# A change to a kernel

A Trainium2 kernel in raw Bass. Each change is traced through the code before it is run; then its result is given, and at the end why.

## The inputs

From the reference program:

~~~python
kernel_name = 'mk_gps_d2_gnn_r8_1b6e70'
~~~

The reference program's inputs, by name, type and shape:

~~~text
x: float32 [2500, 256]
src: int32 [42500]
dst: int32 [42500]
edge_type_8: int32 [42500]
L0_gnn_basis: float32 [4, 256, 256]
L0_gnn_comp: float32 [8, 4]
L0_gnn_loop_weight: float32 [256, 256]
L0_gnn_bias_param: float32 [256]
L0_mix_Wqkv: float32 [768, 256]
L0_mix_bqkv: float32 [768]
L0_mix_Wproj: float32 [256, 256]
L0_mix_bproj: float32 [256]
L0_mix_temperature: float32 [1, 8, 1, 1]
L0_ffn_gate_w: float32 [256, 8]
L0_ffn_gate_b: float32 [8]
L0_ffn_W1: float32 [8, 256, 512]
L0_ffn_b1: float32 [8, 512]
L0_ffn_W2: float32 [8, 512, 256]
L0_ffn_b2: float32 [8, 256]
L1_gnn_W: float32 [8, 256, 64]
L1_gnn_a: float32 [8, 128]
L1_gnn_Wo: float32 [512, 256]
L1_gnn_bo: float32 [256]
L1_mix_Wq: float32 [256, 256]
L1_mix_Wkv: float32 [512, 256]
L1_mix_Wproj: float32 [256, 256]
L1_mix_bproj: float32 [256]
L1_ffn_Wr: float32 [256, 8]
L1_ffn_br: float32 [8]
L1_ffn_W1: float32 [8, 256, 256]
L1_ffn_b1: float32 [8, 256]
L1_ffn_g1: float32 [8, 256]
L1_ffn_be1: float32 [8, 256]
L1_ffn_m1: float32 [8, 256]
L1_ffn_v1: float32 [8, 256]
L1_ffn_W2: float32 [8, 256, 256]
L1_ffn_b2: float32 [8, 256]
L1_ffn_g2: float32 [8, 256]
L1_ffn_be2: float32 [8, 256]
L1_ffn_m2: float32 [8, 256]
L1_ffn_v2: float32 [8, 256]
L1_ffn_Wo: float32 [8, 256, 256]
L1_ffn_bo: float32 [8, 256]
~~~

## The kernel

This version passes the check below. Parts that the changes do not touch are left out, as marked.

~~~python
from contextlib import ExitStack, contextmanager
import concourse.bass as bass
from concourse import mybir
F32 = mybir.dt.float32
F16 = mybir.dt.float16
I32 = mybir.dt.int32
ALU = mybir.AluOpType
ACT = mybir.ActivationFunctionType
AX = mybir.AxisListType.X
ds = bass.ds
P = 128
N = 2500
T = -(-N // P)
NP = T * P
LAST = N - (T - 1) * P
D = 256
K = D // P
E = 42500
EP, EC = 125, 340
assert EP * EC == E
# ... lines 21 to 27 stand in the diff
DH = D // H
SUP = 2
UN = 6
BATCH = 4
NBATCH = -(-((E + T * (P - 1)) // P) // BATCH)
NSLOT = NBATCH * BATCH
PAIRED = (-(-E // P) - T) // BATCH
NSINGLE = NBATCH - PAIRED
SINGLE_AT = [4 + (NBATCH // NSINGLE) * i for i in range(NSINGLE)]
# ... lines 37 to 50 left out
        self.eng, self.sem, self.base, self.k = eng, sem, 0, 0
    def inc(self, ins):
        ins.then_inc(self.sem, 1)
        self.k += 1
# ... lines 55 to 64 left out
        self.base, self.k = start + n * per, 0
def hold(eng, sem, value, held):
    eng.wait_ge(sem, value)
    eng.sem_inc(held, 1)
class Store:
    pass
def tensors(nc, ctx):
    def sb(name, shape, dt=F32):
        return ctx.enter_context(nc.sbuf_tensor(name, shape, dt))
    def ps(name, shape, dt=F32):
        return ctx.enter_context(nc.psum_tensor(name, shape, dt))
    sems = []
    def sem(name):
        sems.append(nc.alloc_semaphore(name))
        return sems[-1]
# ... lines 80 to 84 left out
def layernorm_stats(dve, link, st, stats, mean, var, taken=False):
# ... lines 86 to 95 left out
    link(dve.scalar_tensor_tensor(out=s[:, :, 3], in0=s[:, :, 0], scalar=0.25, in1=s[:, :, 0], op0=ALU.mult, op1=ALU.mult))
# ... lines 97 to 100 left out
CQ = T - 1
PREFIX_AT = 3
TILES_AT = 5
# ... lines 104 to 109 stand in the diff
        dst_i = sb("dst_i", [EP, EC], I32)
        src_i = sb("src_i", [EP, EC], I32)
        et_i = sb("et_i", [EP, EC], I32)
        e_a = sb("e_a", [EP, EC])
        e_i = sb("e_i", [EP, EC], I32)
        e_tile = sb("e_tile", [EP, EC], F16)
        rec_f = sb("rec_f", [EP, EC])
        wide_hot = sb("wide_hot", [EP, max(T * EC, 2 * PC * NSLOT)], F16)
        hot = wide_hot[:, 0:T * EC].rearrange("p (t c) -> p t c", t=T)
# ... lines 119 to 128 stand in the diff
        pos = sb("pos", [EP, EC])
        col_at = sb("col_at", [EP, CQ + SPREAD], F16)
        before = sb("before", [P, P], F16)
# ... lines 132 to 135 left out
        odd_i = sb("odd_i", [SPREAD, 1], I32)
# ... lines 137 to 143 left out
        cell = sb("cell", [P, GC], I32)
# ... lines 145 to 154 left out
        base = sb("base", [SPREAD, 1])
# ... lines 156 to 201 left out
        made = sem("made")
        consts = sem("consts")
# ... lines 204 to 206 left out
        dv = sem("dv")
# ... lines 208 to 231 left out
        h_copied = sem("h_copied")
        h_stored = [sem(f"h_stored{u}") for u in range(2)]
        hot_ready = sem("hot_ready")
# ... lines 235 to 241 stand in the diff
        @block.sync
        def _(sp):
            def load_x(g):
# ... lines 245 to 259 left out
            sp.dma_start(st.x[0:LAST, (T - 1) * D:T * D], io["x"][(T - 1) * P:N, :]).then_inc(x_in[NG - 1], 16)
# ... lines 261 to 267 left out
            sp.dma_start(st.slot_table, v_f[:, :]).then_inc(table_cleared, 16)
# ... lines 269 to 287 left out
        def _(pool):
            pool.memset(st.x[:, (T - 1) * D:T * D], 0.0).then_inc(x_cleared, 1)
            pool.memset(st.ident[:, :], 0.0).then_inc(made, 1)
            pool.memset(before[:, :], 1.0).then_inc(made, 1)
            pool.memset(tiles_before[:, :], 1.0).then_inc(made, 1)
            pool.memset(st.rowmask[:, :], 1.0).then_inc(made, 1)
            pool.memset(spread_t[:, :], 0.0).then_inc(made, 1)
            pool.memset(col_at[:, :], 0.0).then_inc(made, 1)
            pool.memset(pairs_to[:, :], 1.0).then_inc(made, 1)
            pool.memset(odds_before[:, 0:32], 0.0).then_inc(consts, 1)
            pool.memset(odds_before[:, 32:], 1.0).then_inc(made, 1)
            pool.memset(last_tile[:, :], 0.0).then_inc(made, 1)
            pool.wait_ge(made, 9)
            pool.affine_select(out=st.ident[:, :], in_=st.ident[:, :], compare_op=ALU.not_equal, fill=1.0,
                               base=0, pattern=[[-1, P]], channel_multiplier=1).then_inc(consts, 1)
            pool.affine_select(out=spread_t[:, :], in_=spread_t[:, :], compare_op=ALU.not_equal, fill=1.0,
                               base=0, pattern=[[-1, T]], channel_multiplier=1).then_inc(made, 1)
            pool.wait_ge(made, 10)
# ... lines 306 to 308 left out
            pool.memset(col_at[:, CQ:CQ + 1], 1.0).then_inc(consts, 1)
            pool.memset(col_at[:, CQ + 32:CQ + 33], 1.0).then_inc(consts, 1)
            pool.affine_select(out=before[:, :], in_=before[:, :], compare_op=ALU.is_gt, fill=0.0,
                               base=0, pattern=[[1, P]], channel_multiplier=-1).then_inc(made, 1)
            pool.affine_select(out=tiles_before[:, 0:32], in_=tiles_before[:, 0:32], compare_op=ALU.is_gt, fill=0.0,
                               base=0, pattern=[[1, 32]], channel_multiplier=-1).then_inc(consts, 1)
            pool.affine_select(out=tiles_before[:, 32:], in_=tiles_before[:, 32:], compare_op=ALU.is_gt, fill=0.0,
                               base=0, pattern=[[1, SPREAD - 32]], channel_multiplier=-1).then_inc(consts, 1)
            pool.wait_ge(made, 11)
            pool.affine_select(out=before[:, :], in_=before[:, :], compare_op=ALU.not_equal, fill=MARK,
                               base=0, pattern=[[-1, P]], channel_multiplier=1).then_inc(consts, 1)
            pool.iota(st.iota_s[:, :], pattern=[[1, NSLOT]], base=0, channel_multiplier=0, allow_small_or_imprecise_dtypes=True).then_inc(consts, 1)
            pool.memset(ones_e[:, :], 1.0).then_inc(consts, 1)
            pool.affine_select(out=st.rowmask[:, :], in_=st.rowmask[:, :], compare_op=ALU.is_gt, fill=0.0,
                               base=LAST, pattern=[[0, 1]], channel_multiplier=-1).then_inc(consts, 1)
            pool.iota(st.iota[:, :], pattern=[[1, P]], base=0, channel_multiplier=0, allow_small_or_imprecise_dtypes=True).then_inc(consts, 1)
            pool.memset(st.dloc[:, NSLOT:], -1.0).then_inc(consts, 1)
            pool.memset(st.row_src[:, NSLOT:], 0).then_inc(consts, 1)
            pool.memset(st.tile_of[:, NSLOT:], 0).then_inc(consts, 1)
            pool.affine_select(out=pairs_to[:, 0:32], in_=pairs_to[:, 0:32], compare_op=ALU.is_gt, fill=0.0,
                               base=1, pattern=[[1, 32]], channel_multiplier=-1).then_inc(consts, 1)
            pool.affine_select(out=odds_before[:, 32:], in_=odds_before[:, 32:], compare_op=ALU.is_gt, fill=0.0,
                               base=0, pattern=[[1, SPREAD - 32]], channel_multiplier=-1).then_inc(consts, 1)
# ... lines 332 to 337 stand in the diff
                pool.indirect_dma_start(st.slot_cells, bass.IndirectOffsetOnAxis(ap=dst_i[:, at:at + 1], axis=0),
                                        rec_f[:, at:at + 1], None).then_inc(scattered[n % 4], 16)
            pool.wait_ge(b_in, 32)
            for t in range(T):
# ... lines 342 to 356 left out
                part = qk_t[:, :, t * DH:(t + 1) * DH]
                pool.tensor_tensor(part, part, b_qk[:, :].rearrange("p (g e) -> p g e", g=2 * H), ALU.add).then_inc(qk_added, 1)
# ... lines 359 to 363 left out
            for c in range(GC):
                n = min(P, NSLOT - c * P)
                pool.indirect_dma_start(table[0:n, c], None, st.slot_rows,
                                        bass.IndirectOffsetOnAxis(ap=cell[0:n, c:c + 1], axis=0)).then_inc(table_in, 16)
        @block.vector
        def _(dve):
            link = Link(dve, dv)
            dve.memset(zero[:, :], 0.0).then_inc(zeroed, 1)
            dve.memset(v_f[:, :], 0.0).then_inc(zeroed, 1)
            dve.wait_ge(spread_made, 1)
            dve.tensor_copy(spread[:, :, :], spread_t[:, :].unsqueeze(2).broadcast_to([SPREAD, T, EP])).then_inc(spread_copied, 1)
            def norm(lo, hi):
# ... lines 376 to 381 left out
                dve.wait_ge(dv, link.base + link.k)
# ... lines 383 to 389 left out
                dve.sem_inc(var_ready, 1)
            def scaled(lo, hi, n):
                dve.wait_ge(sd_ready, n)
                link(dve.reciprocal(rstd[:, lo:hi], sd[:, lo:hi]))
                dve.sem_inc(rstd_ready, 1)
# ... lines 395 to 415 left out
            dve.wait_ge(consts, NCONST)
# ... lines 417 to 425 left out
            dve.sem_inc(need_ready, 1)
# ... lines 427 to 434 left out
            dve.wait_ge(dv, link.base + link.k)
# ... lines 436 to 438 left out
            dve.sem_inc(start_ready, 1)
# ... lines 440 to 449 left out
            dve.sem_inc(map_ready, 1)
            dve.wait_ge(basis_in, 16 * (NB + 2))
            dve.wait_ge(b_in, 32)
            for t in range(T):
# ... lines 454 to 458 left out
                dve.wait_ge(dv, link.base + link.k)
                dve.sem_inc(slots_taken, 1)
# ... lines 461 to 469 left out
            dve.sem_inc(idx_ready, 1)
            for t in range(LATE, T):
# ... lines 472 to 475 left out
                part = qk_t[:, :, t * DH:(t + 1) * DH]
                dve.tensor_tensor(part, p_qk[:, t % 2].rearrange("p (g e) -> p g e", g=2 * H),
                                  b_qk[:, :].rearrange("p (g e) -> p g e", g=2 * H), ALU.add).then_inc(qk_summed, 1)
            dve.sem_inc(w_rel_ready, 1)
# ... lines 480 to 484 left out
            dve.wait_ge(dv, link.base + link.k)
            link(dve.tensor_scalar(begun[:, :], column[0:T, :], cum[0:T, 0:1], None, ALU.is_ge))
            dve.sem_inc(begun_ready, 1)
# ... lines 488 to 499 left out
            def squares(t):
# ... lines 501 to 504 left out
                part = qk_t[:, :, t * DH:(t + 1) * DH]
                link(dve.tensor_tensor(sq_t, part, part, ALU.mult))
                link(dve.tensor_reduce(st.nrm[:, :].rearrange("p (g t) -> p g t", g=2 * H)[:, :, t:t + 1], sq_t, AX, ALU.add))
            def lengths():
# ... lines 509 to 511 left out
                dve.sem_inc(ss_ready, 1)
                scale = float(DH) ** 0.25
                link.inc(dve.memset(cvec[:, 0:H], scale))
                link.inc(dve.memset(cvec[:, H:], 1.0))
                link.inc(dve.memset(gvec[:, H:], scale))
                link(dve.tensor_scalar(gvec[:, 0:H], st.temp[:, :], scale * scale, None, ALU.mult))
            def factors():
                dve.wait_ge(nrm_ready, 1)
                nrm3 = st.nrm[:, :].rearrange("p (g t) -> p g t", g=2 * H)
                link(dve.tensor_tensor(nrm3, nrm3, cvec[:, :].unsqueeze(2).broadcast_to([P, 2 * H, T]), ALU.mult))
# ... lines 522 to 529 stand in the diff
                if t == 3:
                    dve.wait_ge(tiles_found, 1)
                    link(dve.tensor_scalar(st.tile_of[:, 0:NSLOT], p_x[0:1, 1, 0:NSLOT], -1.0, None, ALU.add))
                if t == SQ_AT - 1:
# ... lines 534 to 536 left out
            dve.wait_ge(table_cleared, 16)
            dve.wait_ge(rec_ready, 1)
            link(dve.tensor_scalar(v_f[:, :], p_rec[0][:, 0:NSLOT], 2048.0, -1.0, ALU.mult, ALU.add))
# ... lines 540 to 553 stand in the diff
                act.wait_ge(var_ready, n)
                nc.scalar.activation(sd[:, lo:hi], sd[:, lo:hi], ACT.Sqrt).then_inc(sd_ready, 1)
            def turned(t):
# ... lines 557 to 569 left out
            def scaled(t):
                act.wait_ge(centered, t + 1)
                nc.scalar.activation(xn[:, t % 3], xn[:, t % 3], ACT.Copy, scale=rstd[:, t:t + 1]).then_inc(xn_ready, 1)
# ... lines 573 to 608 left out
        def _(pe):
            pe.wait_ge(consts, 1)
# ... lines 611 to 617 left out
            def count():
                pe.wait_ge(consts, NCONST)
# ... lines 620 to 688 left out
            for t in range(T):
# ... lines 690 to 699 left out
                for j in range(PC):
# ... lines 701 to 710 left out
            for c in range(GC):
                n = min(P, NSLOT - c * P)
                last = pe.transpose(p_x[:, 0, c * P:c * P + n], table[0:n, c], st.ident[0:n, 0:n])
# ... lines 714 to 726 stand in the diff
    with ExitStack() as ctx:
        sb, ps, sem = tensors(nc, ctx)
        rows = sb("rows", [P, RING, BATCH, D])
        oh = sb("oh", [P, RING, BATCH, P])
        kx = sb("kx", [P, 3, 2, 2, FL])
        kf = sb("kf", [P, 3, 2, 2, FQ])
        kvT = sb("kvT", [P, FQ + FL])
        kvs = sb("kvs", [P, CH, P])
        cst = sb("cst", [P, 1])
        w_f = sb("w_f", [P, CH])
# ... lines 737 to 756 stand in the diff
        kf_used = sem("kf_used")
        kvT_ready = sem("kvT_ready")
        kv_turned = sem("kv_turned")
# ... lines 760 to 799 left out
        def _(pool):
            for s in range(NBATCH):
# ... lines 802 to 804 left out
                for j in range(BATCH):
                    at = FIRST_COLUMN[s] + j
                    pool.indirect_dma_start(rows[:, r, j], None, st.h_rows,
                                            bass.IndirectOffsetOnAxis(ap=st.row_rel[:, at:at + 1], axis=0)).then_inc(gathered[r], 16)
        @block.vector
        def _(dve):
            link = Link(dve, dv)
            q_h = st.qk[:, 0:H * T * DH].rearrange("p (h t e) -> p h t e", h=H, t=T)
# ... lines 813 to 842 stand in the diff
                                  ALU.is_equal).then_inc(oh_ready, 1)
            def tiles_of(s):
                if not s:
                    return None
                step = 1 if s - 1 in SINGLE_AT else SUP
                first = FIRST_COLUMN[s - 1]
                return [dve.value_load(st.tile_of[0:1, k:k + 1], min_val=0, max_val=T - 1) for k in range(first, first + BATCH, step)]
# ... lines 850 to 880 left out
            def key_features(n):
# ... lines 882 to 889 left out
                dve.tensor_tensor(kf[:, n % 3].rearrange("p i t (j e) -> p (i t) j e", e=DH),
                                  pair[:, :, 0:DH].unsqueeze(2).broadcast_to([P, 4, SHIFTS, DH]), shifts, ALU.mult).then_inc(kf_ready, 1)
                dve.tensor_tensor(pair[:, :, DH:DH + DH // 2], pair[:, :, 0:DH // 2], mate[:, :, 0:DH // 2],
                                  ALU.mult).then_inc(kf_ready, 1)
            def fold(p):
                dve.wait_ge(kv_turned, p + 1)
                if p:
                    dve.wait_ge(y_done, CH * BL * p)
                dve.tensor_tensor(kvs[:, 0:CH - 1], p_y[:, :].rearrange("p (c n) -> p c n", n=P),
                                  w_f[:, 0:CH - 1].unsqueeze(2).broadcast_to([P, CH - 1, P]), ALU.mult).then_inc(kvs_ready, 1)
                m = FL - 1
                dve.tensor_scalar(kvs[0:m, CH - 1], p_kv[0:m, 0:P], w_f[0:m, CH - 1:CH], None, ALU.mult).then_inc(kvs_ready, 1)
                if p:
                    dve.wait_ge(y_copied, BL * p)
                dve.tensor_scalar(cst[:, :], kvT[:, FQ + FL - 1:], scale ** 4 / N, None, ALU.mult).then_inc(kvs_ready, 1)
            def part_of(q):
                return slice(2 * (q // BL), 2 * (q // BL) + 2), slice(4 * (q % BL), 4 * (q % BL) + 4)
            def query(q):
                h, t = part_of(q)
                if q >= 2:
                    dve.wait_ge(q3_ready, q - 1)
                dve.tensor_tensor(qn[:, q % 2], q_h[:, h, t], nrm_q[:, h, t].unsqueeze(3).broadcast_to([P, 2, 4, DH]),
                                  ALU.mult).then_inc(qn_ready, 1)
            def query_rest(q):
                dve.wait_ge(hi_ready, q + 1)
                dve.wait_ge(qn_ready, q + 1)
                dve.tensor_tensor(qn[:, q % 2], qn[:, q % 2], q3[:, q % 2, :, :, 0], ALU.subtract).then_inc(rest_ready, 1)
            def query_low(q):
                dve.wait_ge(mid_ready, q + 1)
                dve.wait_ge(rest_ready, q + 1)
                dve.tensor_tensor(q3[:, q % 2, :, :, 2], qn[:, q % 2], q3[:, q % 2, :, :, 1], ALU.subtract).then_inc(q3_ready, 1)
            def query_features(q, c, i):
                n = CH * q + c
# ... lines 923 to 927 left out
            def divide(q):
# ... lines 929 to 931 left out
                y = p_kv[:, :].rearrange("p (t i e) -> p i t e", t=4, i=2)
                if q:
                    dve.wait_ge(y_used, q)
# ... lines 935 to 948 stand in the diff
                if p:
                    s = kv_batch(p, SEAM)
                    sums(s, tiles_of(s))
# ... lines 952 to 957 stand in the diff
                    if m + 1 < HG:
                        keys(HG * p + m + 1)
# ... lines 960 to 965 stand in the diff
                for g in range(BL):
                    q = BL * p + g
                    for c in range(CH):
# ... lines 969 to 976 left out
                        if q + 2 < NB20:
                            if c == 2:
                                query(q + 2)
                            if c == 3:
                                query_rest(q + 2)
# ... lines 982 to 999 left out
        def _(act):
            def spread_keys(n):
                act.wait_ge(kn_ready, n + 1)
                if n >= HG and n % HG < 2:
                    act.wait_ge(f_ready, 2 * CH * BL * (n // HG))
# ... lines 1005 to 1010 left out
            def take_kv(p):
                act.wait_ge(kf_used, HG * (p + 1))
                if p:
                    act.wait_ge(kvs_ready, 3 * p)
                for i in range(2):
                    r = slice(64 * i, 64 * i + DH + 1)
                    nc.scalar.copy(kvT[r, 0:FQ], p_kv[r, :]).then_inc(kvT_ready, 1)
                    nc.scalar.copy(kvT[r, FQ:], p_y[r, 0:FL]).then_inc(kvT_ready, 1)
            def high(q):
                act.wait_ge(qn_ready, q + 1)
                nc.scalar.copy(q3[:, q % 2, :, :, 0], qn[:, q % 2]).then_inc(hi_ready, 1)
            def middle(q):
                act.wait_ge(rest_ready, q + 1)
                nc.scalar.copy(q3[:, q % 2, :, :, 1], qn[:, q % 2]).then_inc(mid_ready, 1)
            def take_q(q):
                act.wait_ge(q_turned, q + 1)
                nc.scalar.copy(qT[0:3 * DH, q % 2], p_qT[0:3 * DH]).then_inc(qT_ready, 1)
            def take_a(q, i):
                act.wait_ge(sel_ready, 12 * q + i + 1)
                if q >= 2:
                    act.wait_ge(f_ready, 2 * CH * (q - 1))
                nc.scalar.copy(a_sb[:, q % 2, i], p_sel[:, i]).then_inc(a_ready, 1)
            def take_y(q):
                act.wait_ge(y_done, CH * (q + 1))
                act.wait_ge(kvs_ready, 3 * (q // BL + 1))
# ... lines 1036 to 1050 stand in the diff
                    take_a(q, 0)
                    take_a(q, 1)
                    if g:
                        take_y(q - 1)
                    if q + 1 < NB20:
                        take_q(q + 1)
                    if q + 2 < NB20:
                        high(q + 2)
                        middle(q + 2)
                if p + 1 < PAIRS:
                    for m in range(2):
                        spread_keys(HG * (p + 1) + m)
                take_y(BL * p + BL - 1)
        @block.tensor
        def _(pe):
# ... lines 1066 to 1083 left out
            def gather_kv(n):
                p, m = n // HG, n % HG
                pe.wait_ge(kf_ready, 2 * (n + 1))
                if m == 0 and p:
                    pe.wait_ge(y_used, BL * p)
# ... lines 1089 to 1097 left out
            def turn_kv(p):
                pe.wait_ge(kvT_ready, 4 * (p + 1))
                if p:
                    pe.wait_ge(y_copied, BL * p)
                for c in range(CH - 1):
                    pe.transpose(p_y[:, c * P:(c + 1) * P], kvT[:, c * P:(c + 1) * P], st.ident[:, :])
                pe.transpose(p_kv[0:FL, 0:P], kvT[:, FQ:], st.ident[:, :]).then_inc(kv_turned, 1)
            def turn_q(q):
                pe.wait_ge(q3_ready, q + 1)
                pe.wait_ge(mid_ready, q + 1)
                if q:
                    pe.wait_ge(qT_ready, q)
                for i in range(2):
                    for t in range(4):
                        last = pe.transpose(p_qT[0:3 * DH, i, t * P:(t + 1) * P], q3[:, q % 2, i, t].rearrange("p k e -> p (k e)"),
                                            ident_b[:, :])
                last.then_inc(q_turned, 1)
            def choose(q, c, i):
                n = 12 * q + 2 * c + i
                if c == 0:
                    pe.wait_ge(qT_ready, q + 1)
                    if q:
                        pe.wait_ge(f_ready, 2 * CH * (q - 1) + 2 * (CH - 1) + i + 1)
                elif c == 1:
                    pe.wait_ge(a_ready, 2 * q + i + 1)
                else:
                    pe.wait_ge(f_ready, 2 * CH * q + 2 * (c - 2) + i + 1)
                pe.matmul(p_sel[:, i], sel[:, c], qT[0:3 * DH + 1, q % 2, i], start=True, stop=True).then_inc(sel_ready, 1)
            def apply(q, c):
                n = CH * q + c
                pe.wait_ge(f_ready, 2 * (n + 1))
                if c == 0:
                    if q:
                        pe.wait_ge(y_copied, q)
                    pe.wait_ge(kvs_ready, 3 * (q // BL + 1))
                for i in range(2):
                    last = pe.matmul(p_y[64 * i:64 * i + 64], kvs[:, c, 64 * i:64 * i + 64], fT[:, n % 3, i],
                                     start=c == 0, stop=c == CH - 1, skip_group_check=True)
                last.then_inc(y_done, 1)
            def turn_y(q):
                pe.wait_ge(y_copied, q + 1)
                if q:
                    pe.wait_ge(y_used, q)
# ... lines 1141 to 1148 stand in the diff
                    turn_y(BL * p - 1)
# ... lines 1150 to 1155 stand in the diff
                    q = BL * p + g
                    if g == 0:
                        for i in range(2):
                            choose(q, 0, i)
                        turn_kv(p)
                    for c in range(CH):
# ... lines 1162 to 1165 left out
                        if c == 0 and q + 1 < NB20:
                            turn_q(q + 1)
                        if c:
                            apply(q, c - 1)
                        if c == CH - 1 and g + 1 < BL:
# ... lines 1171 to 1191 left out
def out0(nc, io, st):
    NO = 3
    with ExitStack() as ctx:
        sb, ps, sem = tensors(nc, ctx)
# ... lines 1196 to 1207 left out
        dv = sem("dv3")
# ... lines 1209 to 1229 left out
        def _(dve):
# ... lines 1231 to 1234 left out
            def spread_of(n):
# ... lines 1236 to 1238 left out
                dve.wait_ge(dv, link.base + link.k)
# ... lines 1240 to 1246 left out
                dve.sem_inc(var_ready, 1)
# ... lines 1248 to 1369 left out
def route0(nc, io, st):
    CP = 8
    with ExitStack() as ctx:
        sb, ps, sem = tensors(nc, ctx)
# ... lines 1374 to 1378 left out
        sel = sb("sel_m", [P, 2, T, NE])
# ... lines 1380 to 1394 left out
        base = sb("base_m", [P, NE])
# ... lines 1396 to 1404 left out
        after = sb("after_m", [1, NBM, NE])
# ... lines 1406 to 1409 left out
        dv = sem("dv_m")
        made = sem("made_m")
        consts = sem("consts_m")
# ... lines 1413 to 1419 left out
        NCONST = 9
# ... lines 1421 to 1432 left out
        def _(pool):
            pool.iota(order[:, :], pattern=[[-1, NE]], base=NE, channel_multiplier=0,
                      allow_small_or_imprecise_dtypes=True).then_inc(consts, 1)
            pool.iota(token[:, :], pattern=[[0, 2], [P, T]], base=-(NP // 2), channel_multiplier=1,
                      allow_small_or_imprecise_dtypes=True).then_inc(consts, 1)
            pool.iota(block_n[:, :], pattern=[[1, NBM]], base=0, channel_multiplier=0,
                      allow_small_or_imprecise_dtypes=True).then_inc(consts, 1)
            pool.iota(iota_l[:, :, :], pattern=[[1, P], [0, CP]], base=0, channel_multiplier=0,
                      allow_small_or_imprecise_dtypes=True).then_inc(consts, 1)
            pool.iota(block_h[:, :, :], pattern=[[1, NBM], [0, CP]], base=0, channel_multiplier=0,
                      allow_small_or_imprecise_dtypes=True).then_inc(consts, 1)
            pool.memset(ones[:, :], 1.0).then_inc(consts, 1)
            pool.memset(blocks[:, :], 1.0).then_inc(consts, 1)
            pool.memset(upper[:, :], 1.0).then_inc(made, 1)
            pool.memset(keep[:, :], 1.0).then_inc(made, 1)
            pool.wait_ge(made, 2)
            pool.affine_select(out=upper[:, :], in_=upper[:, :], compare_op=ALU.is_gt, fill=0.0,
                               base=0, pattern=[[1, P]], channel_multiplier=-1).then_inc(consts, 1)
            pool.memset(keep[:, :].rearrange("p (e c) -> p e c", e=NE)[:, :, 0:1], 0.0).then_inc(consts, 1)
        @block.vector
        def _(dve):
# ... lines 1454 to 1457 left out
            dve.sem_inc(lg_ready, 1)
# ... lines 1459 to 1462 left out
            dve.wait_ge(consts, NCONST)
# ... lines 1464 to 1474 left out
            dve.sem_inc(sel_ready, 1)
# ... lines 1476 to 1514 left out
        def _(pe):
            pe.wait_ge(consts, NCONST)
# ... lines 1517 to 1527 left out
def moe0(nc, io, st):
    RX = 6
    RY = 4
    with ExitStack() as ctx:
        sb, ps, sem = tensors(nc, ctx)
# ... lines 1533 to 1555 left out
        def _(pool):
            def gather(k):
                if k >= RX:
                    pool.wait_ge(x_turned, k - RX + 1)
                pool.indirect_dma_start(xg[:, k % RX], None, st.xn_table,
                                        bass.IndirectOffsetOnAxis(ap=st.from_tok[:, k:k + 1], axis=0)).then_inc(gathered[k % RX], 16)
# ... lines 1562 to 1573 left out
        def _(dve):
# ... lines 1575 to 1586 left out
            def score_weights(side, k):
                part = a_b[:, :, side * HID1:(side + 1) * HID1]
# ... lines 1589 to 1670 left out
def front1(nc, io, st):
    with ExitStack() as ctx:
        sb, ps, sem = tensors(nc, ctx)
# ... lines 1674 to 1704 left out
        dv = sem("dv_front1")
# ... lines 1706 to 1942 left out
def attend(nc, io, st):
# ... lines 1944 to 1955 left out
    with ExitStack() as ctx:
        sb, ps, sem = tensors(nc, ctx)
# ... lines 1958 to 1986 left out
        dv = sem("dv_g")
# ... lines 1988 to 2139 left out
        def _(act):
            def one_hot(s):
                for j in range(BATCH):
                    at = FIRST_COLUMN[s] + j
                    last = nc.scalar.activation(away[:, s % 2, j], st.iota[:, :], ACT.Abs, bias=st.dloc[:, at:at + 1], scale=-1.0)
                last.then_inc(away_ready, 1)
                if s >= RING:
                    act.wait_ge(agg_done, UNIT[s - RING + 1])
                act.wait_ge(away_ready, s + 1)
                nc.scalar.activation(oh[:, s % RING], away[:, s % 2], ACT.Relu, bias=one[:, 0:1], scale=-1.0).then_inc(oh_ready, 1)
# ... lines 2150 to 2240 left out
def out1(nc, io, st):
    with ExitStack() as ctx:
        sb, ps, sem = tensors(nc, ctx)
# ... lines 2244 to 2257 left out
        dv = sem("dvo")
# ... lines 2259 to 2302 left out
        def _(dve):
# ... lines 2304 to 2308 left out
            def early(t):
# ... lines 2310 to 2314 left out
            def middle(t):
                u = t % 2
                dve.wait_ge(m_ready, t + 1)
                m = p_m[:, u, 0:2 * (P + 4)].rearrange("p (c n) -> p c n", c=2)
                d = d_m[:, u].rearrange("p (c g) -> p c g", c=2)
                link(dve.tensor_scalar(d, m[:, :, P:], 1e-6, None, ALU.max))
                link(dve.reciprocal(d_m[:, u], d_m[:, u]))
                if t >= 2:
                    dve.wait_ge(at_turned, t - 1)
                dve.tensor_tensor(at[:, u].rearrange("p (c g e) -> p c g e", c=2, g=4),
                                  m[:, :, 0:P].rearrange("p c (g e) -> p c g e", g=4),
                                  d.unsqueeze(3).broadcast_to([P, 2, 4, DH]), ALU.mult).then_inc(at_ready, 1)
# ... lines 2327 to 2360 left out
            dve.wait_ge(dv, link.base + link.k)
# ... lines 2362 to 2428 left out
def ffn1(nc, io, st):
    with ExitStack() as ctx:
        sb, ps, sem = tensors(nc, ctx)
# ... lines 2432 to 2445 left out
        dv = sem("dv_ffn")
# ... lines 2447 to 2496 left out
        def _(dve):
            link = Link(dve, dv)
            layernorm_stats(dve, link, st, st.stats, mean, sd, taken=True)
            dve.sem_inc(var_ready, 1)
# ... lines 2501 to 2505 left out
            def route(g):
# ... lines 2507 to 2511 left out
                dve.sem_inc(gates_taken, 1)
                link(dve.tensor_reduce(m, x, AX, ALU.max))
                dve.tensor_tensor(x, x, m.unsqueeze(2).broadcast_to(wide), ALU.subtract).then_inc(lg_ready, 1)
# ... lines 2515 to 2517 left out
                dve.tensor_tensor(cw[:, g * BT * NE:(g + 1) * BT * NE].rearrange("p (t e) -> p t e", e=NE), x,
                                  m.unsqueeze(2).broadcast_to(wide), ALU.mult).then_inc(cw_ready, 1)
# ... lines 2520 to 2522 left out
            dve.sem_inc(eps_added, 1)
# ... lines 2524 to 2528 left out
            for n in "12":
# ... lines 2530 to 2535 left out
                dve.sem_inc(folded, 1)
# ... lines 2537 to 2577 left out
        def _(act):
# ... lines 2579 to 2594 left out
            def relu1(n):
                for s in range(K):
                    c = (n % NE) * K + s
                    act.wait_ge(p1_ready, K * n + s + 1)
                    nc.scalar.activation(h1[:, n % 2, s, 0:cols(n)], p_1[:, s, 0:cols(n)], ACT.Relu, bias=par["b1"][:, c:c + 1],
                                         scale=par["g1"][:, c:c + 1]).then_inc(h1_ready, 1)
            def relu2(n):
                if n > 1:
                    act.wait_ge(y_ready, sum_of(n - 2) + 1)
                for s in range(K):
                    c = (n % NE) * K + s
                    act.wait_ge(p2_ready, K * n + s + 1)
                    nc.scalar.activation(h2[:, n % 2, s, 0:cols(n)], p_2[:, s, 0:cols(n)], ACT.Relu, bias=par["b2"][:, c:c + 1],
                                         scale=par["g2"][:, c:c + 1]).then_inc(h2_ready, 1)
# ... lines 2609 to 2726 left out
def program(nc, io):
    with ExitStack() as ctx:
        st = Store()
        def sb(name, shape, dt=F32):
            return ctx.enter_context(nc.sbuf_tensor(name, shape, dt))
        st.x = sb("x", [P, T * D])
        st.ident = sb("ident", [P, P])
        st.iota = sb("iota", [P, P])
        st.w_g0 = sb("w_g0", [P, K, 8])
        st.b_g0 = sb("b_g0", [P, 8])
        st.logit = sb("logit", [P, T, NE])
        st.xn_table = nc.dram_tensor("xn_table", (NP, D), F32).ap()
        st.w_in0 = ctx.enter_context(nc.semaphore("w_in0"))
        st.w_g0_in = ctx.enter_context(nc.semaphore("w_g0_in"))
        st.rowmask = sb("rowmask", [P, 1])
        st.stats = sb("x_stats", [P, T * 6])
        st.row_rel = sb("row_rel", [P, NSLOT], I32)
        st.row_src = sb("row_src", [P, NSLOT + PAD], I32)
        st.dloc = sb("dloc", [P, NSLOT + PAD])
        st.tile_of = sb("tile_of", [1, NSLOT + PAD], I32)
        st.h_table = nc.dram_tensor("h_table", (NP, R * D), F32).ap()
        st.h_rows = st.h_table.rearrange("n (r d) -> (n r) d", r=R)
        with ExitStack() as layer0:
# ... lines 2750 to 2755 stand in the diff
                st.rec_hi = edges.enter_context(nc.sbuf_tensor("rec_hi", [EP, T, PW], F16))
                st.rec_lo = edges.enter_context(nc.sbuf_tensor("rec_lo", [EP, T, PW], F16))
                st.iota_s = edges.enter_context(nc.sbuf_tensor("iota_s", [P, NSLOT], F16))
                st.iota_h = edges.enter_context(nc.sbuf_tensor("iota_h", [EP, P, PW], F16))
                st.w_rel = edges.enter_context(nc.sbuf_tensor("w_rel", [P, K, R * D], F32))
                st.temp = edges.enter_context(nc.sbuf_tensor("temp", [P, H], F32))
# ... lines 2762 to 2766 left out
                st.xT_f = edges.enter_context(nc.sbuf_tensor("xT_f", [P, XR, D], F32))
                st.xT_in = [ctx.enter_context(nc.semaphore(f"xT_in{r}")) for r in range(XR)]
                slots_and_front(nc, io, st)
            st.w_p0 = layer0.enter_context(nc.sbuf_tensor("w_p0", [P, K, D], F32))
# ... lines 2771 to 2774 left out
        st.moe_w_in = ctx.enter_context(nc.semaphore("moe_w_in"))
        st.y_table = nc.dram_tensor("y_table", (NBM * P, D), F32).ap()
        st.weight = sb("pair_weight", [P, 2, T])
        st.pair_slot = sb("pair_slot", [P, NCH], I32)
        st.w_h1 = sb("w_h1", [P, K, HF])
        st.w_a1 = sb("w_a1", [P, K, 2 * H])
# ... lines 2781 to 2789 left out
        st.g_table = nc.dram_tensor("g_table", (NP, ROW1), F32).ap()
        st.d_table = nc.dram_tensor("d_table", (NSLOT, P), mybir.dt.bfloat16).ap()
        st.z_table = nc.dram_tensor("z_table", (NP, H), F32).ap()
        with ExitStack() as gat:
# ... lines 2794 to 2801 left out
            st.qT = gat.enter_context(nc.sbuf_tensor("qT", [P, T * D], F32))
# ... lines 2803 to 2812 left out
            def gat_sb(name, shape):
                return gat.enter_context(nc.sbuf_tensor(name, shape, F32))
# ... lines 2815 to 2851 left out
~~~

## The check

Each version is built for the chip and then run in the instruction-level simulator with its race detector on. The run must end, and the outputs must be finite and agree with the reference within bounds. A version can fail by a data race, a semaphore race, a deadlock, NaN or inf, wrong values, a read of memory that it has not written, or a refusal by the build. The simulator fills memory that was never written with NaN and refuses most reads of bytes that still belong to an earlier tile. The race detector takes semaphore waits and drains, with what follows from them, as order. Queue order serves between TensorE's matmuls and transposes, except in the row-tile case below; on another engine it does not order a compute instruction's write after an earlier compute instruction's read, whatever the distance. It also counts as data races, when nothing orders them, two engines on one PSUM bank and 32-partition quadrant, reads included; two matmuls from different row tiles of one tiling mode into one bank and quadrant; and two Pool instructions in which different Q7 cores both read or both write the same 16 partitions, the cores being counted from each operand's start partition. A wait on an engine's compute instruction covers its earlier compute instructions. Most reads of SBUF or PSUM bytes last written under another tensor's name are refused, padding included.

## Change 1, to the kernel above

~~~diff
--- before.py
+++ after.py
@@ -21,7 +21,7 @@
 R = 8
 NB = 4
 CB = EC // T
-PC = 10
+PC = 11
 PW = PC + PC % 2
 SC = CB - PC
 H = 8
@@ -104,6 +104,13 @@
 SQ_AT = 12
 PUTS = 4
 LATE = TILES_AT + T // PUTS
+PAIRS = H // 2
+HG = T // 2
+SHIFTS = DH // 2
+FQ = SHIFTS * DH
+FL = DH + DH // 2 + 1
+CH = FQ // P + 1
+BL = T // 4
 def slots_and_front(nc, io, st):
     with ExitStack() as ctx:
         sb, ps, sem = tensors(nc, ctx)
@@ -119,10 +126,7 @@
         hi_hot = wide_hot[:, 0:2 * PC * NSLOT].rearrange("p (u j s) -> p u j s", u=2, j=PC)
         lo_rec = sb("lo_rec", [EP, 2, 2, P, PW], F16)
         zero = sb("zero", [P, P], F16)
-        v_f = sb("v_f", [P, NSLOT])
-        v_i = sb("v_i", [P, NSLOT], I32)
-        v_j = sb("v_j", [P, NSLOT], I32)
-        ok_f = sb("ok_f", [P, NSLOT])
+        v_f, v_i = st.v_f, st.v_i
         sq = sb("sq", [P, 2 * D])
         cvec = sb("cvec", [P, 2 * H])
         gvec = sb("gvec", [P, 2 * H])
@@ -235,7 +239,7 @@
         hot_used = sem("hot_used")
         rec_ready = sem("rec_ready")
         block = ctx.enter_context(nc.Block())
-        NCONST = 19
+        NCONST = 22
         scattered_columns = [(t, j) for t in range(T) for j in range(SC)]
         qk_t = st.qk.rearrange("p (g n) -> p g n", g=2 * H)
         v1_t = st.v1.rearrange("p (h n) -> p h n", h=H)
@@ -332,6 +336,9 @@
             pool.memset(last_tile[:, T - 1:T], 1.0).then_inc(consts, 1)
             pool.iota(cell_f[:, :], pattern=[[P, GC]], base=0, channel_multiplier=1, allow_small_or_imprecise_dtypes=True).then_inc(consts, 1)
             pool.memset(table[:, :, :], 0.0).then_inc(consts, 1)
+            pool.memset(st.slot_lo[:, :, PC:], 0.0).then_inc(consts, 1)
+            pool.memset(st.rec_hi[:, :, PC:], 0.0).then_inc(consts, 1)
+            pool.memset(st.rec_lo[:, :, PC:], 0.0).then_inc(consts, 1)
             def scatter(n):
                 t, j = scattered_columns[n]
                 at = t * CB + PC + j
@@ -522,8 +529,26 @@
                 link(dve.tensor_scalar(st.nrm[:, :], st.nrm[:, :], 1e-12, None, ALU.max))
                 link(dve.reciprocal(st.nrm[:, :], st.nrm[:, :]))
                 link(dve.tensor_tensor(nrm3, nrm3, gvec[:, :].unsqueeze(2).broadcast_to([P, 2 * H, T]), ALU.mult))
+            def mixing_constants():
+                link.inc(dve.tensor_copy(st.mix_ident_b[:, :], st.ident[:, :]))
+                link.inc(dve.memset(st.mix_sel[:, :, :], 0.0))
+                for k in range(3):
+                    part = slice(k * DH, (k + 1) * DH)
+                    for c in range(2):
+                        link.inc(dve.tensor_copy(st.mix_turn_b[part, c * DH:(c + 1) * DH], st.ident[part, part]))
+                dve.wait_ge(dv, link.base + link.k)
+                ext = st.mix_turn_b[:, :]
+                a = ext.ap
+                shifted = bass.AP(ext.tensor, ext.offset + DH // 2 + 1, [a[0], [1, SHIFTS], [1, DH]])
+                link.inc(dve.tensor_copy(st.mix_sel[0:3 * DH, 0].rearrange("p (j e) -> p j e", e=DH),
+                                         ext[:, 0:DH].unsqueeze(1).broadcast_to([3 * DH, P // DH, DH])))
+                link.inc(dve.tensor_copy(st.mix_sel[0:3 * DH, 1:CH].rearrange("p c (j e) -> p (c j) e", e=DH), shifted))
+                link.inc(dve.tensor_copy(st.mix_sel[0:3 * DH, CH, DH:DH + DH // 2], ext[:, DH // 2:DH]))
+                link(dve.memset(st.mix_sel[3 * DH:, CH, 0:DH], 1.0))
             for t in range(T):
                 hots(t, t % 2)
+                if t == T // 2 + 1:
+                    mixing_constants()
                 if 2 * t < T:
                     squares(2 * t)
                     squares(2 * t + 1)
@@ -540,14 +565,8 @@
             link(dve.tensor_tensor(v_f[:, :], v_f[:, :], p_rec[1][:, 0:NSLOT], ALU.add))
             dve.wait_ge(tab_turned, 1)
             link(dve.tensor_tensor(v_f[:, :], v_f[:, :], p_x[:, 0, 0:NSLOT], ALU.add))
-            link.inc(dve.tensor_scalar(ok_f[:, :], v_f[:, :], 0.0, None, ALU.is_ge))
             link(dve.tensor_scalar(v_i[:, :], v_f[:, :], 0.0, None, ALU.max))
-            link.inc(dve.tensor_scalar(st.row_rel[:, 0:NSLOT], v_i[:, :], 7, None, ALU.logical_shift_right))
-            link.inc(dve.tensor_scalar(st.row_src[:, 0:NSLOT], v_i[:, :], 10, None, ALU.logical_shift_right))
-            link(dve.tensor_scalar(v_j[:, :], v_i[:, :], P - 1, None, ALU.bitwise_and))
-            link(dve.tensor_copy(v_f[:, :], v_j[:, :]))
-            link(dve.scalar_tensor_tensor(out=v_f[:, :], in0=v_f[:, :], scalar=1.0, in1=ok_f[:, :], op0=ALU.add, op1=ALU.mult))
-            link(dve.tensor_scalar(st.dloc[:, 0:NSLOT], v_f[:, :], -1.0, None, ALU.add))
+            link(dve.tensor_scalar(st.row_rel[:, 0:NSLOT], v_i[:, :], 7, None, ALU.logical_shift_right))
         @block.scalar
         def _(act):
             def deviation(lo, hi, n):
@@ -714,13 +733,6 @@
             last.then_inc(tab_turned, 1)
 GR = BATCH // SUP
 assert GR == 2
-PAIRS = H // 2
-HG = T // 2
-SHIFTS = DH // 2
-FQ = SHIFTS * DH
-FL = DH + DH // 2 + 1
-CH = FQ // P + 1
-BL = T // 4
 def mix0_and_gather(nc, io, st):
     RING = 6
     BF16 = mybir.dt.bfloat16
@@ -737,20 +749,20 @@
         qn = sb("qn", [P, 2, 2, 4, DH])
         q3 = sb("q3", [P, 2, 2, 4, 3, DH], BF16)
         qT = sb("qT0", [P, 2, 2, 4 * P], BF16)
-        ident_b = sb("ident_b", [P, P], BF16)
-        turn_b = sb("turn_b", [3 * DH, 2 * DH], BF16)
-        sel = sb("sel", [3 * DH + 1, CH + 1, P], BF16)
+        ident_b = st.mix_ident_b
+        sel = st.mix_sel
         a_sb = sb("a_sb", [P, 2, 2, 4 * P])
         fT = sb("fT", [P, 3, 2, 4 * P])
         ysb = sb("ysb", [P, 2, 4 * P])
         r_y = sb("r_y", [P, 2, 4])
+        v_j = sb("v_j", [P, NSLOT], I32)
+        ok_f = sb("ok_f", [P, NSLOT])
         p_agg = ps("p_agg", [P, 3, 512])
         p_kv = ps("p_kv", [P, 512])
         p_sel = ps("p_sel", [P, 2, 512])
         p_y = ps("p_y", [P, 512])
         p_qT = ps("p_qT", [P, 2, 512], BF16)
         dv = sem("dv2")
-        consts = sem("consts2")
         kn_ready = sem("kn_ready")
         kx_ready = sem("kx_ready")
         kf_ready = sem("kf_ready")
@@ -813,30 +825,20 @@
             k_h = st.qk[:, H * T * DH:].rearrange("p (h t e) -> p h t e", h=H, t=T)
             nrm_q = st.nrm[:, 0:H * T].rearrange("p (h t) -> p h t", h=H)
             nrm_k = st.nrm[:, H * T:].rearrange("p (h t) -> p h t", h=H)
-            scale = float(DH) ** 0.25
-            link(dve.memset(w_f[:, :], 1.0 / N))
-            link.inc(dve.memset(w_f[P - DH:, CH - 2:CH - 1], 0.5 / N))
-            link(dve.memset(w_f[0:DH, CH - 1:], scale ** 2 / N))
-            link.inc(dve.memset(kvs[:, CH - 1], 0.0))
-            link.inc(dve.memset(kvT[:, :], 0.0))
-            link.inc(dve.memset(kx[:, :, :, :, FL - 1:], 1.0))
-            link.inc(dve.memset(qT[3 * DH:3 * DH + 1, :, :, :], 1.0))
-            link.inc(dve.tensor_copy(ident_b[:, :], st.ident[:, :]))
-            link.inc(dve.memset(sel[:, :, :], 0.0))
-            for k in range(3):
-                part = slice(k * DH, (k + 1) * DH)
-                for c in range(2):
-                    link.inc(dve.tensor_copy(turn_b[part, c * DH:(c + 1) * DH], st.ident[part, part]))
-            dve.wait_ge(dv, link.base + link.k)
-            ext = turn_b[:, :]
-            a = ext.ap
-            shifted = bass.AP(ext.tensor, ext.offset + DH // 2 + 1, [a[0], [1, SHIFTS], [1, DH]])
-            link.inc(dve.tensor_copy(sel[0:3 * DH, 0].rearrange("p (j e) -> p j e", e=DH),
-                                     ext[:, 0:DH].unsqueeze(1).broadcast_to([3 * DH, P // DH, DH])))
-            link.inc(dve.tensor_copy(sel[0:3 * DH, 1:CH].rearrange("p c (j e) -> p (c j) e", e=DH), shifted))
-            link.inc(dve.tensor_copy(sel[0:3 * DH, CH, DH:DH + DH // 2], ext[:, DH // 2:DH]))
-            link(dve.memset(sel[3 * DH:, CH, 0:DH], 1.0))
-            dve.sem_inc(consts, 1)
+            def place_slots():
+                link.inc(dve.tensor_scalar(ok_f[:, :], st.v_f[:, :], 0.0, None, ALU.is_ge))
+                link.inc(dve.tensor_scalar(st.row_src[:, 0:NSLOT], st.v_i[:, :], 10, None, ALU.logical_shift_right))
+                link(dve.tensor_scalar(v_j[:, :], st.v_i[:, :], P - 1, None, ALU.bitwise_and))
+                link(dve.tensor_copy(st.v_f[:, :], v_j[:, :]))
+                link(dve.scalar_tensor_tensor(out=st.v_f[:, :], in0=st.v_f[:, :], scalar=1.0, in1=ok_f[:, :], op0=ALU.add, op1=ALU.mult))
+                link(dve.tensor_scalar(st.dloc[:, 0:NSLOT], st.v_f[:, :], -1.0, None, ALU.add))
+                link(dve.memset(w_f[:, :], 1.0 / N))
+                link.inc(dve.memset(w_f[P - DH:, CH - 2:CH - 1], 0.5 / N))
+                link(dve.memset(w_f[0:DH, CH - 1:], scale ** 2 / N))
+                link.inc(dve.memset(kvs[:, CH - 1], 0.0))
+                link.inc(dve.memset(kvT[:, :], 0.0))
+                link.inc(dve.memset(qT[3 * DH:3 * DH + 1, :, :, :], 1.0))
+                dve.wait_ge(dv, link.base + link.k)
             def one_hot(s):
                 dve.tensor_tensor(oh[:, s % RING], st.iota[:, :].unsqueeze(1).broadcast_to([P, BATCH, P]),
                                   st.dloc[:, FIRST_COLUMN[s]:FIRST_COLUMN[s] + BATCH].unsqueeze(2).broadcast_to([P, BATCH, P]),
@@ -935,14 +937,8 @@
                 link(dve.reciprocal(r_y[:, :, :], y[:, :, :, DH]))
                 dve.tensor_tensor(q_h[:, h, t], y[:, :, :, 0:DH], r_y[:, :, :].unsqueeze(3).broadcast_to([P, 2, 4, DH]),
                                   ALU.mult).then_inc(y_used, 1)
-            query(0)
-            for s in range(3):
-                one_hot(s)
-            query_rest(0)
-            query_low(0)
-            query(1)
-            query_rest(1)
-            query_low(1)
+            scale = float(DH) ** 0.25
+            link(dve.memset(kx[:, :, :, :, FL - 1:], 1.0))
             for p in range(PAIRS):
                 keys(HG * p)
                 keys(HG * p + 1)
@@ -952,6 +948,10 @@
                 key_features(HG * p)
                 if p:
                     divide(BL * p - 1)
+                else:
+                    place_slots()
+                    for s in range(3):
+                        one_hot(s)
                 for m in range(1, HG):
                     s = kv_batch(p, m)
                     tiles = None if s is None else tiles_of(s)
@@ -960,6 +960,12 @@
                     key_features(HG * p + m)
                     if s is not None:
                         sums(s, tiles)
+                    if not p and m in (2, 5):
+                        query(m // 3)
+                    if not p and m in (3, 6):
+                        query_rest(m // 3 - 1)
+                    if not p and m in (4, 7):
+                        query_low(m // 3 - 1)
                 s = y_batch(p, 0, 0)
                 sums(s, tiles_of(s))
                 fold(p)
@@ -1036,15 +1042,15 @@
                 if q >= 2:
                     act.wait_ge(y_turned, q - 1)
                 nc.scalar.activation(ysb[:, q % 2], p_y[:, :], ACT.Identity, bias=cst[:, 0:1]).then_inc(y_copied, 1)
-            act.wait_ge(consts, 1)
-            high(0)
-            middle(0)
-            take_q(0)
-            high(1)
-            middle(1)
             for p in range(PAIRS):
                 for m in range(2 if p else 0, HG):
                     spread_keys(HG * p + m)
+                    if not p and m in (3, 6):
+                        high(m // 3 - 1)
+                    if not p and m in (4, 7):
+                        middle(m // 3 - 1)
+                    if not p and m == 8:
+                        take_q(0)
                 take_kv(p)
                 for g in range(BL):
                     q = BL * p + g
@@ -1141,8 +1147,6 @@
                 for t in range(4):
                     last = pe.transpose(p_kv[:, t * P:(t + 1) * P], ysb[:, q % 2, t * P:(t + 1) * P], st.ident[:, :])
                 last.then_inc(y_turned, 1)
-            pe.wait_ge(consts, 1)
-            turn_q(0)
             for p in range(PAIRS):
                 if p:
                     one_sum(kv_batch(p, SEAM), 0)
@@ -1150,6 +1154,8 @@
                     one_sum(kv_batch(p, SEAM), 1)
                 for m in range(HG):
                     gather_kv(HG * p + m)
+                    if not p and m == 7:
+                        turn_q(0)
                     if m in AT_KV[p]:
                         sums(kv_batch(p, m))
                 for g in range(BL):
@@ -2750,6 +2756,13 @@
             st.qk = layer0.enter_context(nc.sbuf_tensor("qk", [P, 2 * H * T * DH], F32))[:, :]
             st.v1 = layer0.enter_context(nc.sbuf_tensor("v1", [P, H * T * (DH + 1)], F32))[:, :]
             st.nrm = layer0.enter_context(nc.sbuf_tensor("nrm", [P, 2 * H * T], F32))
+            bf16, made = mybir.dt.bfloat16, {}
+            for n, shape, dt in (("ident_b", [P, P], bf16), ("turn_b", [3 * DH, 2 * DH], bf16),
+                                 ("sel", [3 * DH + 1, CH + 1, P], bf16)):
+                made[n] = layer0.enter_context(nc.sbuf_tensor("mix_" + n, shape, dt))
+            st.mix_ident_b, st.mix_turn_b, st.mix_sel = made["ident_b"], made["turn_b"], made["sel"]
+            st.v_f = layer0.enter_context(nc.sbuf_tensor("v_f", [P, NSLOT], F32))
+            st.v_i = layer0.enter_context(nc.sbuf_tensor("v_i", [P, NSLOT], I32))
             with ExitStack() as edges:
                 st.slot_hi = edges.enter_context(nc.sbuf_tensor("slot_hi", [EP, EC], F32))
                 st.slot_lo = edges.enter_context(nc.sbuf_tensor("slot_lo", [EP, T, PW], F16))
~~~

### Trace

1. Hunks in order. `PC` goes 10 to 11, so `PW = PC + PC % 2` goes 10 to 12 and `SC` 7 to 6. `PAIRS` to `BL` move up, before `slots_and_front`. `v_f`, `v_i` come from `st`; `v_j`, `ok_f` leave the first stage. `NCONST` goes 19 to 22, with three Pool memsets of the columns `PC:` in `slot_lo`, `rec_hi`, `rec_lo`. `mixing_constants()` runs on Vector at t = 11. The tail of the first stage keeps only `v_i` and `row_rel`. The second stage loses `turn_b` and `consts2`, takes `ident_b` and `sel` from `st`, gains `v_j` and `ok_f`. `place_slots()`, the queries, `high`/`middle`/`take_q(0)` and `turn_q(0)` move inside the p = 0 key loop. `program` allocates `mix_*`, `v_f`, `v_i` in `layer0`.

2. Constants count. Printed increments of `consts` in the old Pool stream: odds_before low, ident, col_at twice, tiles_before twice, before, iota_s, ones_e, rowmask, iota, dloc, row_src, tile_of, pairs_to, odds_before high, last_tile, cell_f, table: 19. Three more make 22, equal to `NCONST`. The waits at 22 can be met, since the three memsets come before the first scatter and before `pool.wait_ge(b_in, 32)`.

3. Is the pad column written before it is read? With PC = 11 and PW = 12, column 11 is in `slot_lo`, `rec_hi`, `rec_lo`, each [125, 20, 12] fp16. The new memsets write exactly `[:, :, 11:12]` under those names, and Vector passes `dve.wait_ge(consts, NCONST)` before the table work. Writes of columns 0:11 elsewhere are disjoint bytes. The writer of `iota_h`, and the expressions forming `lo_rec`, are left out; both are shaped with `PW`, and no printed line leaves their pad unwritten.

4. Sizes with PC = 11. T = 20, EC = 340, CB = 17. (42500 + 2540) // 128 = 351, so NBATCH = 88 and NSLOT = 352. `wide_hot` is max(6800, 7744) fp16, holding `hi_hot` exactly (2 * 11 * 352 = 7744) and `hot` in 6800. Scattered columns fall from 140 to 120; both divide by 4, so the four `scattered` semaphores still share evenly. `at = t * 17 + 11 + j` ends at 19 * 17 + 16 = 339, in bounds.

5. Space. The first stage gains 1408 (wide_hot), 2048 (lo_rec), 240 (three pads), 512 (iota_h), 256 + 128 + 1536 (mix tensors) and loses 2816 bytes: about 3.3 KB per partition. The second stage holds `v_f`, `v_i`, `v_j`, `ok_f` more, 5632 bytes. The total cannot be formed from the printed lines, so a space refusal stays a small open risk.

6. `mixing_constants`. DH = 32, SHIFTS = 16, FQ = 512, CH = 5. The identity copies run on partitions 0:32, 32:64, 64:96, same partitions in and out. `sel` is zeroed with `link.inc`, then `dve.wait_ge(dv, link.base + link.k)` covers the zeroing and the `turn_b` copies before `shifted` reads. `shifted` starts at 17 and ends at 17 + 15 + 31 = 63, inside the 64-column row. Its target `sel[0:96, 1:5]` has 512 elements, and 16 * 32 = 512. `sel[96:, 5, 0:32]` starts at partition 96. `st.ident` is complete by the earlier wait at 22. Does the last `link` leave any copy unfinished? A wait on an engine's compute instruction covers its earlier compute instructions, and the second stage begins in a later block.

7. First-stage tail. `v_i` is linked, then `row_rel` is linked. `v_f` keeps its final value for `place_slots` under the same `layer0` name. No printed first-stage line reads `dloc` or `row_src` in 0:NSLOT.

8. `place_slots`. `ok_f` and `row_src` are issued with `inc`; `v_j` is linked, which covers the read of `v_f` before `tensor_copy(st.v_f, v_j)` overwrites it. The chain to `dloc` is linked, so `one_hot(0..2)` reads finished values. `w_f` writes after the first fill touch disjoint parts. The final wait covers `kvs`, `kvT` and `qT`.

9. The removed wait on `consts2`: who now orders each memset before its reader on another engine? `kx[..., 48:]` is linked before `keys(0)`, and PE's `gather_kv` waits on `kf_ready`, a later Vector increment. `kvT` zeroing: ACT's `take_kv(0)` waits `kf_used` 10, which needs key_features(9), issued after `place_slots`. `qT` row 96: PE's `choose(0, 0, i)` waits `qT_ready` 1, from `take_q(0)`, from `q_turned`, from `q3_ready` 1, from `query_low(0)` at m = 4, after `place_slots` has waited. `kvs` is next touched by Vector's `fold`, after the same wait. `sel` and `ident_b` come from the earlier block. `scale` is assigned before any closure using it is called.

10. Deadlock over the moved queries, HG = 10. On Vector: `query(0)` m = 2, `query_rest(0)` m = 3, `query_low(0)` m = 4; for q = 1, m = 5, 6, 7 (5 // 3 = 1, 6 // 3 - 1 = 1, 7 // 3 - 1 = 1). On ACT: `high(0)` after spread_keys(3), `middle(0)` after spread_keys(4), `high(1)` after 6, `middle(1)` after 7, `take_q(0)` after 8.
At Vector m = 3, `hi_ready` 1 needs spread_keys(3), fed by keys(3) at m = 2, and `qn_ready` 1 from m = 2: both are behind Vector already. At m = 4, `mid_ready` 1 needs spread_keys(4), fed by keys(4) at m = 3, and `rest_ready` 1 from m = 3. The same holds at m = 6 and 7 with keys(6) and keys(7).

11. PE side. `turn_q(0)` stands after `gather_kv(7)` and needs `q3_ready` 1 and `mid_ready` 1, both from m = 4. ACT's `take_q(0)` holds ACT after spread_keys(8) until PE finishes it; PE needs key_features(7), which needs spread_keys(7), already issued. Vector's key_features(8) needs spread_keys(8), also issued before the hold. Could batch sums close a cycle? PE places sums(m) after gather m and Vector places its own after key_features(m). Vector's m = 8 sums come after all that `turn_q(0)` needs, and `one_hot(0..2)` precede the first sums. No cycle appears.

12. PSUM. `p_qT` is [P, 2, 512] bf16, 2 KiB, one bank, beside 3 + 1 + 2 + 1 banks: eight in all. The Trainium skill's PSUM page says a transpose of 2-byte elements clears the written-bits of its own bank; the open accumulation of the keys lies in `p_kv` and `p_y`, so it is undisturbed. ACT reads `p_qT` after `q_turned`, and `turn_q(1)` waits `qT_ready` 1.

13. Weighing: the riskiest new access is PE's read of `qT` row 96 without the old `consts2` wait; it closes through `pe.wait_ge(qT_ready, q + 1)` back to `query_low(0)`. The pad column closes by the three memsets and the count of 22. What remains is unprinted `PW` uses and the space total. The forecast is that the version passes.

Verdict before the run: it passes the check (chance of passing: 83 in 100).

### Result

The version passed the check.

## Why change 1 passed

A near version read memory that it had not written, or went out of bounds:

~~~text
RuntimeError: Attempt to read data for sbuf tensor slot_lo (id: 27) accessed memory that's partially uninitialized
~~~

From that version to this one:

~~~diff
--- before.py
+++ after.py
@@ -240,5 +240,5 @@
         rec_ready = sem("rec_ready")
         block = ctx.enter_context(nc.Block())
-        NCONST = 19
+        NCONST = 22
         scattered_columns = [(t, j) for t in range(T) for j in range(SC)]
         qk_t = st.qk.rearrange("p (g n) -> p g n", g=2 * H)
@@ -337,4 +337,7 @@
             pool.iota(cell_f[:, :], pattern=[[P, GC]], base=0, channel_multiplier=1, allow_small_or_imprecise_dtypes=True).then_inc(consts, 1)
             pool.memset(table[:, :, :], 0.0).then_inc(consts, 1)
+            pool.memset(st.slot_lo[:, :, PC:], 0.0).then_inc(consts, 1)
+            pool.memset(st.rec_hi[:, :, PC:], 0.0).then_inc(consts, 1)
+            pool.memset(st.rec_lo[:, :, PC:], 0.0).then_inc(consts, 1)
             def scatter(n):
                 t, j = scattered_columns[n]
@@ -937,5 +940,4 @@
             scale = float(DH) ** 0.25
             link(dve.memset(kx[:, :, :, :, FL - 1:], 1.0))
-            early = {2: (query, 0), 3: (query_rest, 0), 4: (query_low, 0), 5: (query, 1), 6: (query_rest, 1), 7: (query_low, 1)}
             for p in range(PAIRS):
                 keys(HG * p)
@@ -959,7 +961,10 @@
                     if s is not None:
                         sums(s, tiles)
-                    if not p and m in early:
-                        step, q = early[m]
-                        step(q)
+                    if not p and m in (2, 5):
+                        query(m // 3)
+                    if not p and m in (3, 6):
+                        query_rest(m // 3 - 1)
+                    if not p and m in (4, 7):
+                        query_low(m // 3 - 1)
                 s = y_batch(p, 0, 0)
                 sums(s, tiles_of(s))
~~~

The change raises `PC` from 10 to 11, and `PW = PC + PC % 2` then gives 12. `slot_lo`, `rec_hi` and `rec_lo` are allocated with `PW` columns, so column 11 now exists in each of the 20 tiles. At `PC` 10 there was no such column.

The place where this could most easily have broken is that pad. `pool.memset(st.slot_lo[:, :, PC:], 0.0)` and its two companions write it, each with `.then_inc(consts, 1)`. `NCONST = 22` counts them: the printed Pool stream gave 19 increments and these make 22. Vector's `dve.wait_ge(consts, NCONST)` and the one in PE's `count()` therefore cover the fill.

The near version has neither the three memsets nor the raised count. Its run stops on a read of `slot_lo` that is "partially uninitialized", which fits the pad beside written columns. The message names the tensor but not the reading instruction, and the reader is in lines left out. The message names `slot_lo` alone; that `rec_hi` and `rec_lo` would fail alike is likely and not run.

The deciding rule is the check's own: a version can fail by a read of memory that it has not written. The removed `consts2` wait is replaced by chains such as `qT_ready` back to `q3_ready`. The pass is the simulator's; no chip run is given.

The trace in hindsight. Step 3 decided it, with the count in step 2: column 11 of the [125, 20, 12] buffers is written by the three memsets, and 19 + 3 = 22 matches `NCONST`. The near run confirms that without them `slot_lo` is read partly unwritten.



The result settles the open space question of step 5 and the unprinted `PW` uses of step 3, `iota_h` and `lo_rec` among them: the build fits and no unwritten read was found. Step 3 rested on left-out lines for the reader of the pad. Step 7 rested on printed lines only for early readers of `dloc` and `row_src`. Step 11 rested on unprinted batch schedules; the run ended, so no deadlock arose.

To carry over. When a constant makes a rounded-up width exceed the columns filled, as `PW` over `PC` here, find who writes the pad columns before a full-width read, and recount the semaphore total that covers those writes.
